# A change to a kernel

A Trainium2 kernel in raw Bass. Each change is traced through the code before it is run; then its result is given, and at the end why.

## The inputs

From the reference program:

~~~python
kernel_name = 'mk_gps_d2_gnn_r32_5e556d'
~~~

The reference program's inputs, by name, type and shape:

~~~text
x: float32 [3125, 256]
src: int32 [50000]
dst: int32 [50000]
edge_type_8: int32 [50000]
L0_gnn_W0: float32 [256, 512]
L0_gnn_b0: float32 [256]
L0_gnn_W1: float32 [256, 512]
L0_gnn_b1: float32 [256]
L0_mix_wq: float32 [256, 256]
L0_mix_bq: float32 [256]
L0_mix_wk: float32 [256, 256]
L0_mix_bk: float32 [256]
L0_mix_wv: float32 [256, 256]
L0_mix_bv: float32 [256]
L0_mix_wo: float32 [256, 256]
L0_mix_bo: float32 [256]
L0_ffn_Wr: float32 [256, 8]
L0_ffn_br: float32 [8]
L0_ffn_W1: float32 [8, 256, 256]
L0_ffn_b1: float32 [8, 256]
L0_ffn_g1: float32 [8, 256]
L0_ffn_be1: float32 [8, 256]
L0_ffn_m1: float32 [8, 256]
L0_ffn_v1: float32 [8, 256]
L0_ffn_W2: float32 [8, 256, 256]
L0_ffn_b2: float32 [8, 256]
L0_ffn_g2: float32 [8, 256]
L0_ffn_be2: float32 [8, 256]
L0_ffn_m2: float32 [8, 256]
L0_ffn_v2: float32 [8, 256]
L0_ffn_Wo: float32 [8, 256, 256]
L0_ffn_bo: float32 [8, 256]
L1_gnn_weight: float32 [8, 256, 256]
L1_gnn_bias: float32 [256]
L1_mix_w_qkv: float32 [256, 1536]
L1_mix_w_out: float32 [512, 256]
L1_mix_b_out: float32 [256]
L1_ffn_Wg: float32 [256, 8]
L1_ffn_bg: float32 [8]
L1_ffn_bias: float32 [8]
L1_ffn_W1: float32 [8, 256, 512]
L1_ffn_b1: float32 [8, 512]
L1_ffn_W2: float32 [8, 512, 256]
L1_ffn_b2: float32 [8, 256]
~~~

## The kernel

This version passes the check below. Parts that the changes do not touch are left out, as marked.

~~~python
from contextlib import ExitStack
import concourse.bass as bass
from concourse import mybir
P = 128
N = 3125
D = 256
E = 50000
NT = (N + P - 1) // P
LAST = N - (NT - 1) * P
GT = 4
NG = NT // GT
EP = 125
EC = E // EP
CH = 32
PART = 8
HOTS = 16
# ... lines 17 to 19 left out
TURNS = (NCH + CH - 1) // CH
SLOTS = TURNS * CH
ROW = D + 4
DS = D + 2
NE = 8
# ... lines 25 to 28 left out
COLS = 4
HCOLS = 2
CPT = 16
C0 = TURNS * CPT
# ... lines 33 to 42 left out
LN_EPS = 1e-5
BN_EPS = 1e-3
F32 = mybir.dt.float32
F16 = mybir.dt.float16
# ... lines 47 to 51 left out
ds = bass.ds
class Steps:
    def __init__(self, eng, sem):
        self.eng, self.sem, self.base = eng, sem, 0
        self.t = self.per = self.k = 0
    def did(self, ins):
        ins.then_inc(self.sem, 1)
        self.k += 1
    def count(self):
        return self.t * self.per + (self.base + self.k)
    def wait(self):
        self.eng.wait_ge(self.sem, self.count())
    def link(self, ins):
        self.did(ins)
        self.wait()
    def turn(self, t, per):
        if not self.per:
            self.base, self.k = self.base + self.k, 0
        assert not self.per or self.k == self.per, (self.k, self.per)
        self.t, self.per, self.k = t, per, 0
    def ended(self, turns):
        assert self.k == self.per, (self.k, self.per)
        self.base, self.t, self.per, self.k = self.base + turns * self.per, 0, 0, 0
def tiles(eng):
    with eng.Fori(0, NT // 2) as i:
        for s in range(2):
# ... lines 78 to 86 stand in the diff
    yield TURNS - 1, 1
def chunks(eng):
    yield 0, 0, 0, 0, 0
# ... lines 90 to 97 left out
def program(nc, T, out, stop=None):
    with ExitStack() as ctx:
        def sb(name, shape, dt=F32):
            return ctx.enter_context(nc.sbuf_tensor(name, shape, dt))
        def sem(name):
            return ctx.enter_context(nc.semaphore(name))
        def dram(name, shape):
            return nc.dram_tensor(name, shape, F32, kind="Internal").ap()
        bank = [ctx.enter_context(nc.psum_tensor(f"bank{i}", [P, 512], F32)) for i in range(8)]
# ... lines 107 to 110 left out
        ys = dram("ys", (XCH * P, D))
        X = sb("X", [P, (NT + 1) * D])
# ... lines 113 to 119 stand in the diff
        idxb = sb("idxb", [P, CH], I32)
        ident = sb("ident", [P, P])
        tri = sb("tri", [P, P])
        trin = sb("trin", [P, P])
        ones = sb("ones", [P, P])
# ... lines 125 to 127 left out
        iota16 = sb("iota16", [P, SLOTS], F16)
        bias = sb("bias", [P, 9, D])
        small = sb("small", [P, 384])
        WA = sb("WA", [P, 16384])
        RA = sb("RA", [P, 7296])
# ... lines 133 to 145 left out
        gw = [view(WA, 12288 + 1024 * i, (4, D)) for i in range(2)]
# ... lines 147 to 154 left out
        MP = view(AGG, 4608, (4, D))
# ... lines 156 to 158 left out
        bo_e = sb("bo_e", [NE, D])
# ... lines 160 to 168 left out
        oh = view(WA, 0, (NT, EC))
        pos = AGG[:, 400:800]
        scan = [AGG[:, 800:1200], AGG[:, 1200:1600]]
# ... lines 172 to 177 stand in the diff
        permA1 = [RA[:, 6192 + 128 * s:6320 + 128 * s].bitcast(F16) for s in range(HCOLS)]
        permR1 = [RA[:, 6448 + 208 * s:6656 + 208 * s].bitcast(F16) for s in range(HCOLS)]
# ... lines 180 to 187 left out
        mb = [RA[:, 2048 + 256 * s:2304 + 256 * s] for s in range(2)]
# ... lines 189 to 193 left out
        cT = [view(RA, 4656 + 512 * s, (4, P)) for s in range(2)]
        nb = [RA[:, 5680 + 256 * s:5936 + 256 * s] for s in range(2)]
        ho = [RA[:, 1024 + 2048 * s:3072 + 2048 * s] for s in range(2)]
# ... lines 197 to 199 left out
        rs = RA[:, 7168:7232]
# ... lines 201 to 204 left out
        rt = view(RA, 6144, (8, GT * NE))
        wT = RA[0:NE, 6400:6400 + GT * P]
# ... lines 207 to 209 left out
        logits, best = view(RA, 3600, (NT, NE)), view(RA, 3800, (NT, NE))
# ... lines 211 to 220 left out
        def xt(t):
            return X[:, ds(t * D, D)]
        consts = sem("consts")
        pool_step, dve_step, act_step = sem("pool_step"), sem("dve_step"), sem("act_step")
        phase = sem("phase")
        x_in = sem("x_in")
        edges_in = sem("edges_in")
        w_in = sem("w_in")
        stored = sem("stored")
        hall_stored = [sem(f"hall_stored{s}") for s in range(2)]
        out_stored = sem("out_stored")
        x_pad = sem("x_pad")
        xs_zeroed, scattered = sem("xs_zeroed"), sem("scattered")
        xs_in = [sem(f"xs_in{s}") for s in range(2)]
        ys_stored = [sem(f"ys_stored{s}") for s in range(2)]
        var_ready, std_ready = sem("var_ready"), sem("std_ready")
# ... lines 237 to 242 stand in the diff
        added = sem("added")
        class Barrier:
            def __init__(self, eng):
                self.eng, self.n = eng, 0
            def __call__(self):
                self.n += 1
                self.eng.drain().then_inc(phase, 1)
                self.eng.wait_ge(phase, 5 * self.n)
        S = {n: sem(n) for n in (
# ... lines 252 to 266 left out
        FREE, READY = 1, 3
        def wait_alone(eng, signal, value):
            if not isinstance(value, int):
                value = eng.to_reg(value)
                eng.wait_ge(consts, 6)
            eng.wait_ge(signal, value)
# ... lines 273 to 416 left out
        def _(dve):
# ... lines 418 to 422 left out
            def stats(n):
                with dve.Fori(0, NT) as t:
                    st.turn(t, 1)
                    st.did(dve.bn_stats(STAT[:, ds(t * 6, 6)], xt(t)))
# ... lines 427 to 442 stand in the diff
            st.did(dve.tensor_copy(iota[:, :], iotai[:, :]))
            st.did(dve.tensor_copy(iota16[:, :], iotai[:, :]))
# ... lines 445 to 477 left out
            def place(n):
# ... lines 479 to 505 left out
                st.link(dve.tensor_scalar(m[3], m[2], 1.0, float(P), ALU.add, ALU.mult))
                st.link(dve.tensor_tensor(g[0], m[3], f[1], ALU.add))
                st.did(dve.tensor_scalar(g[1], g[0], 11, None, ALU.logical_shift_right))
# ... lines 509 to 521 stand in the diff
                hif, lof, vf = RA[:, 3500:3500 + SLOTS], RA[:, 3916:3916 + SLOTS], RA[:, 4332:4332 + SLOTS]
# ... lines 523 to 529 left out
                st.link(dve.tensor_scalar(IDX[n][:, :], ri, -1.0, 0.0, ALU.add, ALU.max))
                st.link(dve.tensor_tensor(LOC[n][:, :], li, hif, ALU.subtract))
            dve.wait_ge(edges_in, 48)
# ... lines 533 to 539 stand in the diff
            for k in range(2):
                b, g, be, m, v = (bn[:, 5 * k + j, :] for j in range(5))
                dve.tensor_scalar(sc[:, 2 * k, :], v, BN_EPS, None, ALU.add).then_inc(var_ready, 1)
# ... lines 543 to 557 left out
            def onehots(n, i, q):
                for s in range(q * PART, (q + 1) * PART):
                    ins = dve.tensor_scalar(hot[:, s % HOTS, :], iota[:, 0:P], LOC[n][:, ds(i * CH + s, 1)], None, ALU.is_equal)
                ins.then_inc(hot_ready, 1)
            def aggregate(layer, dst, stride, cols, banks, work, after=None):
# ... lines 563 to 567 left out
                for i, here in turns(dve):
                    for s in range(CH):
# ... lines 570 to 578 left out
                        a = dst[:, ds(starts[s % LOADS], cols)]
                        dve.tensor_tensor(a, a, bank[banks[s % len(banks)]][:, 0:cols], ALU.add).then_inc(added, 1)
# ... lines 581 to 587 stand in the diff
                                indices(n, i + 1, q)
# ... lines 589 to 593 left out
            def kv_bias(t, s):
                dve.wait_ge(S["c1_p"], t + READY)
                dve.wait_ge(S["c1_kv"], t + FREE)
                p = bank[3]
                dve.tensor_tensor(kb[s], p[:, 0:D], bias[:, 0, :], ALU.add).then_inc(S["c1_kb"], 1)
                dve.tensor_tensor(vb[s][:, 0:D], p[:, D:2 * D], bias[:, 1, :], ALU.add).then_inc(S["c1_v"], 1)
# ... lines 600 to 604 left out
            def q_bias(t, s):
# ... lines 606 to 608 left out
                for m in range(2):
                    ins = dve.tensor_scalar(kb[s][:, m * P:(m + 1) * P], p[:, m * P:(m + 1) * P], bq[:, m:m + 1], 0.0,
# ... lines 611 to 615 left out
            def q_normalise(t, s):
# ... lines 617 to 620 left out
                dve.reciprocal(nr[s][:, NE:2 * NE], nr[s][:, 0:NE]).then_inc(S["c2_r"], 1)
                dve.wait_ge(S["c2_r"], t + 1)
                dve.wait_ge(S["c2_oT"], t + FREE)
# ... lines 624 to 626 left out
            def q_out(t, s):
                dve.wait_ge(S["c2_y"], t + READY)
                dve.tensor_tensor(xt(t), xt(t), bank[4][:, D:2 * D], ALU.add).then_inc(S["c2_x"], 1)
            def x_plus(t, s):
                dve.wait_ge(S["i_y"], t + READY)
                dve.wait_ge(added, t * UNIT + (SLOTS * 2 + 6 + 1 + PSB))
# ... lines 633 to 657 stand in the diff
            for h in range(2):
                for a in range(4):
# ... lines 660 to 662 left out
                                           bank[4 + h][r, hd * HEAD0:(hd + 1) * HEAD0]))
                    st.did(dve.tensor_copy(kvbd[r, h, D + hd:D + hd + 1], bank[4 + h][r, D:D + 1]))
            barrier()
            dense(0)
            st.did(dve.memset(AGG[:, :], 0.0))
            barrier()
            barrier()
            aggregate(1, AGG, DS, D, [0, 1], {3: q_bias, 5: q_feature, 9: q_normalise, 14: q_out})
# ... lines 671 to 673 left out
            dve.wait_ge(S["d_u"], 2 + 2 * NT)
            stats(4)
            barrier()
            def x_add(g, n_tiles, e, scale, psum_banks, sig_y, sig_acc, sig_b):
# ... lines 678 to 682 left out
                for j in range(n_tiles):
                    x_ = xt(g * GT + j)
# ... lines 685 to 696 stand in the diff
                st.link(dve.tensor_tensor(v[0], bank[6][:, 0:n].rearrange("p (t e) -> p t e", e=NE),
                                          gate_b[:, 0:1, :].to_broadcast([P, T_, NE]), ALU.add))
                st.link(dve.tensor_reduce(rt[:, 1, 0:T_], v[0], AX.X, ALU.max))
                dve.tensor_tensor(v[2], v[0], rt[:, 1, 0:T_].unsqueeze(2).to_broadcast([P, T_, NE]), ALU.subtract
                                  ).then_inc(S["f_rm"], 1)
                dve.wait_ge(S["f_re"], g + 1)
                st.link(dve.tensor_reduce(rt[:, 4, 0:T_], v[3], AX.X, ALU.add))
                st.link(dve.reciprocal(rt[:, 5, 0:T_], rt[:, 4, 0:T_]))
                dve.tensor_tensor(v[6], v[3], rt[:, 5, 0:T_].unsqueeze(2).to_broadcast([P, T_, NE]), ALU.mult
                                  ).then_inc(S["f_w"], 1)
                dve.wait_ge(S["f_wT"], g + 1)
                dve.tensor_copy(wT[:, 0:T_ * P], bank[7][0:NE, 0:T_ * P]).then_inc(S["f_wTs"], 1)
                dve.wait_ge(S["f_b"], g + 1)
                for j in range(T_):
# ... lines 711 to 716 stand in the diff
            dve.wait_ge(S["f_acc"], (NG + 1) * NE + 1)
# ... lines 718 to 725 left out
            norm(XN[:, 0:D], 0).then_inc(S["g_in"], 1)
            for t, s in tiles(dve):
                st.turn(t, 3)
                if not isinstance(t, int):
                    norm(XN[:, ds(t * ROW + ROW, D)], t + 1).then_inc(S["g_in"], 1)
# ... lines 731 to 747 stand in the diff
            st.did(dve.tensor_scalar(DT[0:64, :, 0:64], b1[0:64, :, 0:64], 1.0 / N, None, ALU.mult))
            dve.tensor_scalar(DT[64:P, :, 64:P], b1[64:P, :, 64:P], 1.0 / N, None, ALU.mult).then_inc(S["g_dtr"], 1)
            dve.wait_ge(S["g_mp"], 1)
            for h in range(2):
                ins = dve.tensor_copy(MP[:, 2 * h:2 * h + 2, :].rearrange("p a b -> p (a b)"), bank[2 + h][:, :])
            ins.then_inc(S["g_mps"], 1)
# ... lines 754 to 760 left out
            with dve.Fori(0, NT) as t:
                norm(XN[:, ds(t * ROW, D)], t).then_inc(S["r_in"], 1)
# ... lines 763 to 765 left out
            for t in range(NT):
                st.did(dve.max(best[:, t, :], logits[:, t, :]))
# ... lines 768 to 783 stand in the diff
            c = starts(2, NE, XSLOTS)
            st.did(dve.tensor_scalar(wexp[:, 0:XSLOTS], bank[1][:, 0:XSLOTS], float(NE - 1), float(WST), ALU.min, ALU.mult))
            st.did(dve.tensor_scalar(bexp[:, 0:XSLOTS], bank[1][:, 0:XSLOTS], float(NE - 1), float(BST), ALU.min, ALU.mult))
            for k in range(TOP):
                st.did(dve.memset(ipos[:, k * NT:(k + 1) * NT], float(DUMP + k * P)))
            st.wait()
# ... lines 790 to 812 left out
            for g in range(NT // OG):
                dve.wait_ge(gathered[g], 16 * (3 * TURNS + TOP * OG))
                for k in range(TOP):
                    for t in range(g * OG, (g + 1) * OG):
                        x_ = xt(t)
                        ins = dve.scalar_tensor_tensor(x_, yr[k][:, t, 0:D], MV[:, 2 + k, t:t + 1], x_, ALU.mult, ALU.add)
                        if (k, t) != (TOP - 1, g * OG + OG - 1):
                            st.did(ins)
                    if k < TOP - 1:
                        st.wait()
                ins.then_inc(S["x_done"], 1)
        @block.scalar
        def _(act):
            barrier = Barrier(act)
            for name, k in CREDIT["act"].items():
                act.sem_inc(S[name], k)
# ... lines 829 to 843 stand in the diff
                act.wait_ge(S["c1_T"], t + READY)
                act.wait_ge(S["c1_p"], t + FREE)
                act.copy(xT[s].rearrange("p a b -> p (a b)"), bank[2][:, 0:D]).then_inc(S["c1_xT"], 1)
            def k_exp(t, s):
                act.wait_ge(S["c1_kb"], t + 1)
                act.wait_ge(S["c1_kf"], t + FREE)
                act.activation(eb[s], kb[s], ACT.Exp).then_inc(S["c1_e"], 1)
            def q_in(t, s):
                wait_alone(act, S["c2_T"], t + FREE)
# ... lines 853 to 857 left out
            def q_exp(t, s):
                act.wait_ge(S["c2_qb"], t + 1)
                act.wait_ge(S["c2_qf"], t + FREE)
                for m in range(2):
                    ins = act.activation(eb[s][:, m * P:(m + 1) * P], bank[2][:, D + m * P:D + (m + 1) * P], ACT.Exp,
                                         bias=bq[:, m:m + 1])
                ins.then_inc(S["c2_e"], 1)
            def q_outT(t, s):
# ... lines 866 to 868 left out
            def attn_in(t, s):
# ... lines 870 to 872 left out
                act.wait_ge(S["i_y"], t + FREE)
                act.copy(xT[s].rearrange("p a b -> p (a b)"), bank[2][:, 0:D]).then_inc(S["i_xT"], 1)
            def dense(layer):
                o = NT * layer
                def load(t, s):
                    wait_alone(act, S["d_T"], t + (o + FREE))
                    act.copy(xin[s], XN[:, ds(t * ROW, D)]).then_inc(S["d_in"], 1)
                load(0, 0)
                for t, s in tiles(act):
                    if not isinstance(t, int):
                        load(t + 1, 1 - s)
# ... lines 884 to 907 stand in the diff
                        if first:
# ... lines 909 to 911 left out
                        else:
                            act.wait_ge(S["f_l2"], g * 16 + (2 * e + m + 4))
                            if m == 0:
                                act.wait_ge(S["f_y"], g * NE + (e + FREE))
                        act.activation(h[e % 2][:, m, 0:T_ * P], bank[(2 if first else 0) + m][:, 0:T_ * P], ACT.Relu,
# ... lines 917 to 937 stand in the diff
                    ins = act.activation(sq[:, k * 512:(k + 1) * 512], bank[6 + k][:, :], ACT.Square)
# ... lines 939 to 944 stand in the diff
                    act.wait_ge(S["g_h"], t * 4 + (q + 1 + 5))
# ... lines 946 to 956 stand in the diff
                wait_alone(act, S["i_T"], t + (NT + FREE))
                act.copy(xin[s], XN[:, ds(t * ROW, D)]).then_inc(S["i_in"], 1)
            gate_in(0, 0)
            for t, s in tiles(act):
                if not isinstance(t, int):
                    gate_in(t + 1, 1 - s)
                act.wait_ge(S["i_T"], t + (NT + READY))
# ... lines 964 to 970 stand in the diff
                act.wait_ge(S["e_l1"], d + FREE)
                act.copy(xT[s].rearrange("p a b -> p (a b)"), bank[s][:, 0:D]).then_inc(S["e_xT"], 1)
            x_T(0, 0)
            for c, s, before, now, after in chunks(act):
# ... lines 975 to 977 left out
                act.wait_ge(S["e_l2"], c + FREE)
                act.activation(hT[s].rearrange("p a b -> p (a b)"), bank[4 + s][:, :], ACT.Relu).then_inc(S["e_hT"], 1)
            barrier()
        @block.tensor
        def _(pe):
# ... lines 983 to 985 left out
            pe.sem_inc(perm_used, COLS)
            barrier()
            def close(b, start, stop):
# ... lines 989 to 996 stand in the diff
            def starts(n, rows, bins, slots):
# ... lines 998 to 1001 left out
                pe.matmul(b0[0:bins, 64:65], c, ones[0:rows, 0:1], start=True, stop=True).then_inc(prefix_ready, 1)
# ... lines 1003 to 1008 left out
            for n in range(2):
                starts(n, EP, NT, SLOTS)
                if n == 0:
                    pe.wait_ge(perm_ready, 1)
# ... lines 1013 to 1019 stand in the diff
                for k in range(src.shape[-1] // P):
                    mm = pe.transpose(dst[:, k * P:(k + 1) * P], src[:, k * P:(k + 1) * P], ident[:, :])
                return mm
            def kv_T(t, s):
                pe.wait_ge(S["c1_in"], t + READY)
                pe.wait_ge(S["c1_xT"], t + FREE + 1)
                transpose(bank[2], xin[s]).then_inc(S["c1_T"], 1)
            def kv_products(t, s):
                pe.wait_ge(S["c1_xT"], t + READY)
                pe.wait_ge(S["c1_v"], t + FREE + 1)
# ... lines 1030 to 1057 left out
            def q_outT(t, s):
# ... lines 1059 to 1070 left out
            def attn_out(t, s):
# ... lines 1072 to 1075 left out
                pe.matmul(bank[3][:, 0:D], ones[0:1, :], bias[0:1, 7, :], start=False, stop=True).then_inc(S["i_y"], 1)
            def aggregate(layer, cols, banks, work):
                for i, here in turns(pe):
                    for s in range(CH):
                        at = i * CH + (SLOTS * layer + s)
                        if s % PART == 0:
                            pe.wait_ge(hot_ready, (i + TURNS * layer) * (CH // PART) + (s // PART + 1))
                        pe.wait_ge(gathered[s], i * 16 + (TURNS * layer + 1) * 16)
                        pe.wait_ge(added, at + (1 + PSB - len(banks)))
                        pe.matmul(bank[banks[s % len(banks)]][:, 0:cols], hot[:, s % HOTS, :], ring[:, s, 0:cols],
                                  start=True, stop=True).then_inc(summed, 1)
                        beside(work, i, here, s)
# ... lines 1088 to 1102 stand in the diff
                inT(0, 0)
                for t, s in tiles(pe):
                    if not isinstance(t, int):
                        inT(t + 1, 1 - s)
# ... lines 1107 to 1114 stand in the diff
            aggregate(0, DS, [0, 1], {1: kv_T, 4: kv_products, 12: kv_sums})
            for h in range(2):
# ... lines 1117 to 1122 left out
            aggregate(1, D, [0, 1], {0: q_T, 2: q_products, 7: q_kv, 11: q_outT, 13: q_out})
            close(6, start=False, stop=True).then_inc(perm_done, 1)
# ... lines 1125 to 1131 stand in the diff
                for k in range(2):
                    for j in range(T_):
# ... lines 1134 to 1142 left out
                def first(e):
                    for m in range(2):
                        pe.wait_ge(S["f_h1"], g * 16 + (2 * e + m + FREE))
                        for k in range(2):
                            mm = pe.matmul(bank[2 + m][:, 0:W], w1[:, e, k, m * P:(m + 1) * P], xg[:, k, 0:W],
                                           start=(k == 0), stop=(k == 1))
                        mm.then_inc(S["f_l1"], 1)
                def second(e):
                    pe.wait_ge(S["f_h1"], g * 16 + (2 * e + 1 + READY))
                    for m in range(2):
                        pe.wait_ge(S["f_h2"], g * 16 + (2 * e + m + FREE))
                        for k in range(2):
                            mm = pe.matmul(bank[m][:, 0:W], w2[:, e, k, m * P:(m + 1) * P], h1[e % 2][:, k, 0:W],
                                           start=(k == 0), stop=(k == 1))
                        mm.then_inc(S["f_l2"], 1)
                def third(e):
                    pe.wait_ge(S["f_h2"], g * 16 + (2 * e + 1 + READY))
                    pe.wait_ge(S["f_acc"], g * NE + e + 1)
                    for j in range(T_):
                        for k in range(2):
# ... lines 1163 to 1186 stand in the diff
            pe.matmul(bank[1][:, :], zeros[:, 0:P], zeros[:, :], start=True, stop=False)
            def xn_T(t, s):
                pe.wait_ge(S["g_c"], t + 1)
                pe.wait_ge(S["g_xT"], t + FREE + 1)
                transpose(bank[0], xin[s]).then_inc(S["g_T"], 1)
            xn_T(0, 0)
            for t, s in tiles(pe):
# ... lines 1194 to 1200 left out
                                       start=(k == 0), stop=(k == 1))
                mm.then_inc(S["g_kvp"], 1)
# ... lines 1203 to 1209 stand in the diff
                                       start=(k == 0), stop=(k == 1))
                    mm.then_inc(S["g_h"], 1)
# ... lines 1212 to 1220 left out
            pe.wait_ge(S["g_hd"], 2 * NT + 1)
# ... lines 1222 to 1252 left out
            def second(d, s, start):
                pe.wait_ge(S["e_hT"], d + READY)
                pe.wait_ge(S["e_y"], d + FREE)
                for k in range(4):
                    mm = pe.matmul(bank[6 + s][:, 0:D], hT[s][:, k, :], WA[:, ds(start + (NE * WST + D * k), D)],
                                   start=(k == 0), stop=(k == 3))
                mm.then_inc(S["e_l2"], 1)
# ... lines 1260 to 1304 left out
~~~

## The check

Each version is built for the chip and then run in the instruction-level simulator with its race detector on. The run must end, and the outputs must be finite and agree with the reference within bounds. A version can fail by a data race, a semaphore race, a deadlock, NaN or inf, wrong values, a read of memory that it has not written, or a refusal by the build. The simulator fills memory that was never written with NaN and refuses most reads of bytes that still belong to an earlier tile.

## Change 1, to the kernel above

~~~diff
--- before.py
+++ after.py
@@ -78,9 +78,10 @@
             yield i * 2 + s, s
     yield NT - 1, 0
 def groups(eng):
-    with eng.Fori(0, NG) as g:
-        yield g, GT
-    yield NG, NT - NG * GT
+    with eng.Fori(0, NG - 1) as g:
+        yield g, GT, GT
+    yield NG - 1, GT, NT - NG * GT
+    yield NG, NT - NG * GT, 0
 def turns(eng):
     with eng.Fori(0, TURNS - 1) as i:
         yield i, 2
@@ -113,7 +114,7 @@
         XN = sb("XN", [P, NT * ROW])
         AGG = sb("AGG", [P, (NT + 1) * DS])
         STAT = sb("STAT", [P, NT * 6])
-        MV = sb("MV", [P, 8, NT])
+        MV = sb("MV", [P, 8, NT + 1])
         IDX = [sb(f"IDX{i}", [P, SLOTS], I32) for i in range(2)]
         LOC = [sb(f"LOC{i}", [P, SLOTS]) for i in range(2)]
         TIL = [sb(f"TIL{i}", [P, SLOTS], I32) for i in range(2)]
@@ -172,6 +173,8 @@
         tmpi = [AGG[:, 1600 + 400 * i:2000 + 400 * i].bitcast(I32) for i in range(5)]
         tmpf = [AGG[:, 3600 + 400 * i:4000 + 400 * i] for i in range(6)]
         moves = [AGG[:, 4400:6000], WA[:, 10368:11968]]
+        minus = [[AGG[:, 3600:4000], AGG[:, 4000:4400]], [IDX[1][:, 0:EC].bitcast(F32), LOC[1][:, 0:EC]]]
+        away = [RA[:, 6928 + 64 * s:6992 + 64 * s].bitcast(F16) for s in range(2)]
         edges = [RA[:, 400 * i:400 * i + 400].bitcast(I32) for i in range(3)]
         permA = [RA[:, 1200 + 128 * s:1328 + 128 * s].bitcast(F16) for s in range(COLS)]
         permR = [RA[:, 1712 + 208 * s:1920 + 208 * s].bitcast(F16) for s in range(COLS)]
@@ -237,6 +240,7 @@
         counts_ready, prefix_ready = sem("counts_ready"), sem("prefix_ready")
         nch_ready, chend_ready, ge_ready, til_ready = (sem(n) for n in ("nch_ready", "chend_ready", "ge_ready", "til_ready"))
         perm_ready, perm_used, perm_done = sem("perm_ready"), sem("perm_used"), sem("perm_done")
+        moves_ready, abs_ready, place_ready = sem("moves_ready"), sem("abs_ready"), sem("place_ready")
         idx_ready, hot_ready = sem("idx_ready"), sem("hot_ready")
         gathered = [sem(f"gathered{s}") for s in range(CH)]
         summed = sem("summed")
@@ -427,16 +431,16 @@
                 st.ended(NT)
                 st.wait()
                 f = STAT[:, :].rearrange("p (t c) -> p c t", c=6)
-                st.did(dve.tensor_tensor(MV[:, 2, :], f[:, 1, :], f[:, 4, :], ALU.add))
-                st.did(dve.tensor_tensor(MV[:, 3, :], f[:, 1, :], f[:, 4, :], ALU.subtract))
-                st.link(dve.tensor_tensor(MV[:, 4, :], f[:, 2, :], f[:, 5, :], ALU.add))
-                st.did(dve.tensor_scalar(MV[:, 0, :], MV[:, 2, :], 0.5, None, ALU.mult))
-                st.link(dve.scalar_tensor_tensor(MV[:, 5, :], MV[:, 3, :], 0.25, MV[:, 3, :], ALU.mult, ALU.mult))
-                st.link(dve.scalar_tensor_tensor(MV[:, 6, :], MV[:, 4, :], 1.0 / D, MV[:, 5, :], ALU.mult, ALU.add))
-                dve.tensor_scalar(MV[:, 7, :], MV[:, 6, :], LN_EPS, None, ALU.add).then_inc(var_ready, 1)
+                st.did(dve.tensor_tensor(MV[:, 2, 0:NT], f[:, 1, :], f[:, 4, :], ALU.add))
+                st.did(dve.tensor_tensor(MV[:, 3, 0:NT], f[:, 1, :], f[:, 4, :], ALU.subtract))
+                st.link(dve.tensor_tensor(MV[:, 4, 0:NT], f[:, 2, :], f[:, 5, :], ALU.add))
+                st.did(dve.tensor_scalar(MV[:, 0, 0:NT], MV[:, 2, 0:NT], 0.5, None, ALU.mult))
+                st.link(dve.scalar_tensor_tensor(MV[:, 5, 0:NT], MV[:, 3, 0:NT], 0.25, MV[:, 3, 0:NT], ALU.mult, ALU.mult))
+                st.link(dve.scalar_tensor_tensor(MV[:, 6, 0:NT], MV[:, 4, 0:NT], 1.0 / D, MV[:, 5, 0:NT], ALU.mult, ALU.add))
+                dve.tensor_scalar(MV[:, 7, 0:NT], MV[:, 6, 0:NT], LN_EPS, None, ALU.add).then_inc(var_ready, 1)
                 dve.wait_ge(std_ready, n)
-                st.link(dve.reciprocal(MV[:, 1, :], MV[:, 2, :]))
-                st.did(dve.scalar_tensor_tensor(MV[:, 4, :], MV[:, 0, :], -1.0, MV[:, 1, :], ALU.mult, ALU.mult))
+                st.link(dve.reciprocal(MV[:, 1, 0:NT], MV[:, 2, 0:NT]))
+                st.did(dve.scalar_tensor_tensor(MV[:, 4, 0:NT], MV[:, 0, 0:NT], -1.0, MV[:, 1, 0:NT], ALU.mult, ALU.mult))
             def norm(dst, t):
                 return dve.tensor_scalar(dst, xt(t), MV[:, 0, ds(t, 1)], MV[:, 1, ds(t, 1)], ALU.subtract, ALU.mult)
             dve.wait_ge(consts, 6)
@@ -509,13 +513,18 @@
                 st.link(dve.tensor_scalar(g[2], g[0], 2047, None, ALU.bitwise_and))
                 st.did(dve.tensor_copy(m[2], g[1]))
                 st.link(dve.tensor_copy(m[3], g[2]))
+                for k in range(2):
+                    ins = dve.tensor_scalar(minus[n][k][0:EP, :], m[2 + k], -1.0, None, ALU.mult)
+                ins.then_inc(moves_ready, 1)
+                dve.wait_ge(moves_ready, n + 1)
                 if n == 0:
                     st.link(dve.memset(z16, 0.0))
-            def column(n, c, free, A, R):
+            def column(n, c, free, A, R, shared):
                 q, r, hi, lo = (moves[n][0:EP, ds(c + EC * k, 1)] for k in range(4))
                 dve.wait_ge(perm_used, free)
-                dve.tensor_scalar(A[0:EP, 0:P], iota16[0:EP, 0:P], q, hi, ALU.is_equal, ALU.mult)
-                dve.tensor_scalar(A[0:EP, P:2 * P], iota16[0:EP, 0:P], q, lo, ALU.is_equal, ALU.mult)
+                if not shared:
+                    dve.tensor_scalar(A[0:EP, 0:P], iota16[0:EP, 0:P], q, hi, ALU.is_equal, ALU.mult)
+                    dve.tensor_scalar(A[0:EP, P:2 * P], iota16[0:EP, 0:P], q, lo, ALU.is_equal, ALU.mult)
                 dve.tensor_scalar(R[0:EP, :], iota16[0:EP, :], r, None, ALU.is_equal).then_inc(perm_ready, 1)
             def moved(n, bank_hi, bank_lo):
                 dve.wait_ge(perm_done, n + 1)
@@ -533,7 +542,7 @@
             place(0)
             with dve.Fori(0, EC // COLS) as i:
                 for s in range(COLS):
-                    column(0, i * COLS + s, i * COLS + (s + 1), permA[s], permR[s])
+                    column(0, i * COLS + s, i * COLS + (s + 1), permA[s], permR[s], s % 2 == 1)
             moved(0, bank[2], bank[3])
             place(1)
             dve.wait_ge(w_in, 16 * 21)
@@ -581,7 +590,7 @@
                         beside(work, i, here, s)
                         if layer < 2 and s % 2 and not (layer == 1 and here == 1):
                             c = i * CPT + (C0 * layer + s // 2)
-                            column(1, c, c + (EC + COLS - HCOLS + 1), permA1[s // 2 % HCOLS], permR1[s // 2 % HCOLS])
+                            column(1, c, c + (EC + COLS - HCOLS + 1), permA1[s // 2 % HCOLS], permR1[s // 2 % HCOLS], True)
                         if s % PART == PART - 1:
                             q = s // PART
                             if here == 2:
@@ -633,25 +642,24 @@
                 dve.tensor_tensor(xt(t), xt(t), bank[3][:, 0:D], ALU.add).then_inc(S["i_x"], 1)
             def dense(layer):
                 if layer == 0:
-                    st.link(dve.tensor_scalar(MV[:, 2, :], AGG[:, 0:NT * DS].rearrange("p (t c) -> p c t", c=DS)[:, D, :], 1.0,
+                    st.link(dve.tensor_scalar(MV[:, 2, 0:NT], AGG[:, 0:NT * DS].rearrange("p (t c) -> p c t", c=DS)[:, D, :], 1.0,
                                               None, ALU.max))
-                    st.link(dve.reciprocal(MV[:, 3, :], MV[:, 2, :]))
-                def mean(t, s):
-                    dve.wait_ge(S["d_T"], t + (NT * layer + FREE))
+                    st.did(dve.memset(MV[:, 3, NT:NT + 1], 0.0))
+                    st.link(dve.reciprocal(MV[:, 3, 0:NT], MV[:, 2, 0:NT]))
+                def mean(t, s, free):
+                    dve.wait_ge(S["d_T"], free)
                     dve.tensor_scalar(nb[s], AGG[:, ds(t * DS, D)], MV[:, 3, ds(t, 1)], None, ALU.mult).then_inc(S["d_nb"], 1)
-                mean(0, 0)
+                o = NT * layer
+                mean(0, 0, o + FREE)
+                mean(1, 1, o + FREE + 1)
                 for t, s in tiles(dve):
-                    st.turn(t, 1)
                     if not isinstance(t, int):
-                        mean(t + 1, 1 - s)
-                    dve.wait_ge(S["d_y"], t + (NT * layer + READY))
-                    st.did(dve.tensor_tensor(mb[s], bank[2 + s][:, 0:D], bias[:, 3 + layer, :], ALU.add))
-                    st.wait()
+                        mean(t + 2, s, t + (o + FREE + 2))
+                    dve.wait_ge(S["d_y"], t + (o + READY))
                     if layer == 0:
-                        dve.tensor_scalar(XN[:, ds(t * ROW, D)], mb[s], 0.0, None, ALU.max).then_inc(S["d_u"], 1)
+                        dve.tensor_scalar(XN[:, ds(t * ROW, D)], bank[2 + s][:, 0:D], 0.0, None, ALU.max).then_inc(S["d_u"], 1)
                     else:
-                        dve.scalar_tensor_tensor(xt(t), mb[s], 0.0, xt(t), ALU.max, ALU.add).then_inc(S["d_u"], 1)
-                st.ended(NT)
+                        dve.scalar_tensor_tensor(xt(t), bank[2 + s][:, 0:D], 0.0, xt(t), ALU.max, ALU.add).then_inc(S["d_u"], 1)
             st.link(dve.memset(AGG[:, :], 0.0))
             aggregate(0, AGG, DS, DS, [0, 1], {6: kv_bias, 9: k_feature})
             dve.wait_ge(S["kv_done"], 1)
@@ -685,12 +693,14 @@
                     ins = dve.scalar_tensor_tensor(x_, bank[psum_banks + j // 2][:, (j % 2) * D:(j % 2 + 1) * D],
                                                    scale[:, j * NE + e:j * NE + e + 1], x_, ALU.mult, ALU.add)
                 ins.then_inc(S[sig_acc], 1)
-            for g, T_ in groups(dve):
-                st.turn(g, 4)
+            def norm_group(g, n_tiles):
                 dve.wait_ge(S["f_T"], g + 1)
-                for j in range(T_):
+                for j in range(n_tiles):
                     ins = norm(xgin[:, j, :], g * GT + j)
                 ins.then_inc(S["f_in"], 1)
+            norm_group(0, GT)
+            for g, T_, next_T in groups(dve):
+                st.turn(g, 4)
                 dve.wait_ge(S["f_r"], g + 1)
                 n = T_ * NE
                 v = [rt[:, k, 0:n].rearrange("p (t e) -> p t e", e=NE) for k in range(8)]
@@ -711,6 +721,8 @@
                     x_ = xt(g * GT + j)
                     ins = dve.tensor_tensor(x_, x_, bank[6 + j // 2][:, (j % 2) * D:(j % 2 + 1) * D], ALU.add)
                 ins.then_inc(S["f_bx"], 1)
+                if next_T:
+                    norm_group(g + 1, next_T)
                 for e in range(NE):
                     x_add(g, T_, e, rt[:, 6, :], 4, "f_y", "f_acc", "f_bx")
             st.ended(NG + 1)
@@ -731,17 +743,17 @@
                 dve.wait_ge(S["g_sq"], t + 1)
                 st.link(dve.tensor_reduce(rs[:, 0:16], sq.rearrange("p (h e) -> p h e", e=HEAD1), AX.X, ALU.add))
                 dve.tensor_scalar(rs[:, 16:32], rs[:, 0:16], 1.0 / HEAD1, LN_EPS, ALU.mult, ALU.add).then_inc(S["g_var"], 1)
-                for q in range(2, 4):
-                    dve.wait_ge(S["g_h"], t * 4 + (q + 1 + 5))
-                    if q == 2:
-                        dve.wait_ge(hall_stored[s], t * 8 + (16 - 8 * s))
-                    dve.tensor_copy(ho[s][:, q * 512:(q + 1) * 512], bank[2 + q][:, :]).then_inc(S["g_hd"], 1)
                 dve.wait_ge(S["g_std"], t + 1)
                 st.link(dve.reciprocal(rs[:, 32:48], rs[:, 48:64]))
                 st.link(dve.tensor_tensor(rs[:, 0:8], rs[:, 32:40], rs[:, 40:48], ALU.mult))
                 dve.wait_ge(S["g_dt"], t + 1)
                 dve.tensor_tensor(kc.rearrange("p (h e) -> p h e", e=HEAD1), bank[6][:, :].rearrange("p (h e) -> p h e", e=HEAD1),
                                   rs[:, 0:8].unsqueeze(2).to_broadcast([P, NE, HEAD1]), ALU.mult).then_inc(S["g_kc"], 1)
+                for q in range(2, 4):
+                    dve.wait_ge(S["g_h"], t * 4 + (q + 1 + 5))
+                    if q == 2:
+                        dve.wait_ge(hall_stored[s], t * 8 + (16 - 8 * s))
+                    dve.tensor_copy(ho[s][:, q * 512:(q + 1) * 512], bank[2 + q][:, :]).then_inc(S["g_hd"], 1)
             st.ended(NT)
             dve.wait_ge(S["g_dt"], NT + 2)
             b1 = bank[1][:, :].rearrange("p (a b) -> p a b", b=P)
@@ -768,16 +780,16 @@
             st.wait()
             for t in range(NT):
                 st.did(dve.max_index(bestat[:, t, :], best[:, t, :], logits[:, t, :]))
-            dve.tensor_tensor(MV[:, 4, :], best[:, :, 1], best[:, :, 0], ALU.subtract).then_inc(S["r_d"], 1)
+            dve.tensor_tensor(MV[:, 4, 0:NT], best[:, :, 1], best[:, :, 0], ALU.subtract).then_inc(S["r_d"], 1)
             st.wait()
             for k in range(TOP):
                 st.did(dve.tensor_copy(chosen[:, k, :], bestat[:, :, k]))
             st.wait()
             st.link(dve.tensor_tensor(chosen[:, :, NT - 1], chosen[:, :, NT - 1], beyond[:, :].to_broadcast([P, TOP]), ALU.add))
             dve.wait_ge(S["r_e"], 1)
-            st.link(dve.tensor_scalar(MV[:, 6, :], MV[:, 5, :], 1.0, None, ALU.add))
-            st.link(dve.reciprocal(MV[:, 2, :], MV[:, 6, :]))
-            st.did(dve.tensor_tensor(MV[:, 3, :], MV[:, 2, :], MV[:, 5, :], ALU.mult))
+            st.link(dve.tensor_scalar(MV[:, 6, 0:NT], MV[:, 5, 0:NT], 1.0, None, ALU.add))
+            st.link(dve.reciprocal(MV[:, 2, 0:NT], MV[:, 6, 0:NT]))
+            st.did(dve.tensor_tensor(MV[:, 3, 0:NT], MV[:, 2, 0:NT], MV[:, 5, 0:NT], ALU.mult))
             items = chosen.rearrange("p k t -> p (k t)")
             for e in range(NE):
                 st.did(dve.tensor_scalar(mask[:, e, :], items, float(e), 0.0, ALU.is_equal, ALU.add, accum_out=small[:, e:e + 1]))
@@ -829,15 +841,31 @@
             def std(n, dst, src):
                 act.wait_ge(var_ready, n)
                 act.activation(dst, src, ACT.Sqrt).then_inc(std_ready, 1)
-            std(1, MV[:, 2, :], MV[:, 7, :])
-            barrier()
+            std(1, MV[:, 2, 0:NT], MV[:, 7, 0:NT])
+            barrier()
+            def column(n, c, free, count, A, y):
+                q, hi, lo = (moves[n][0:EP, ds(c + EC * k, 1)] for k in (0, 2, 3))
+                wait_alone(act, perm_used, free)
+                act.activation(y[0:EP, :], iota16[0:EP, 0:P], ACT.Abs, bias=q, scale=-1.0).then_inc(abs_ready, 1)
+                wait_alone(act, abs_ready, count)
+                act.activation(A[0:EP, 0:P], y[0:EP, :], ACT.Relu, bias=hi, scale=minus[n][0][0:EP, ds(c, 1)])
+                act.activation(A[0:EP, P:2 * P], y[0:EP, :], ACT.Relu, bias=lo, scale=minus[n][1][0:EP, ds(c, 1)]
+                               ).then_inc(place_ready, 1)
+            act.wait_ge(moves_ready, 1)
+            with act.Fori(0, EC // COLS) as i:
+                for s in range(1, COLS, 2):
+                    column(0, i * COLS + s, i * COLS + (s + 1), i * (COLS // 2) + (s // 2 + 1), permA[s], away[s // 2 % 2])
             std(2, sc[:, 1, :], sc[:, 0, :])
             std(3, sc[:, 3, :], sc[:, 2, :])
             barrier()
-            def gathering(work):
+            def gathering(layer, work):
                 for i, here in turns(act):
                     for s in range(CH):
                         beside(work, i, here, s)
+                        if layer < 2 and s % 2 and not (layer == 1 and here == 1):
+                            m = s // 2
+                            c = i * CPT + (C0 * layer + m)
+                            column(1, c, c + (EC + COLS - HCOLS + 1), c + (EC // 2 + 1), permA1[m % HCOLS], away[m % 2])
             def kv_in(t, s):
                 wait_alone(act, S["c1_T"], t + FREE)
                 act.copy(xin[s], XN[:, ds(t * ROW, D)]).then_inc(S["c1_in"], 1)
@@ -884,24 +912,22 @@
                     act.wait_ge(S["d_T"], t + (o + READY))
                     act.wait_ge(S["d_y"], t + (o + FREE))
                     act.copy(cT[s].rearrange("p a b -> p (a b)"), bank[s][:, :]).then_inc(S["d_cT"], 1)
-            gathering({0: kv_in, 1: k_exp})
+            gathering(0, {0: kv_in, 7: k_exp})
             barrier()
             dense(0)
             barrier()
             barrier()
-            gathering({0: q_in, 1: q_exp, 2: q_outT})
+            gathering(1, {0: q_in, 4: q_exp, 12: q_outT})
             barrier()
             dense(1)
-            std(4, MV[:, 2, :], MV[:, 7, :])
-            barrier()
-            for g, T_ in groups(act):
+            std(4, MV[:, 2, 0:NT], MV[:, 7, 0:NT])
+            barrier()
+            for g, T_, next_T in groups(act):
                 act.wait_ge(S["f_T"], g + 2)
                 act.wait_ge(S["f_l1"], g * 16 + 1)
                 for k in range(2):
                     ins = act.copy(xg[:, k, 0:T_ * P], bank[k][:, 0:T_ * P])
                 ins.then_inc(S["f_xT"], 1)
-                act.wait_ge(S["f_rm"], g + 1)
-                act.activation(rt[:, 3, 0:T_ * NE], rt[:, 2, 0:T_ * NE], ACT.Exp).then_inc(S["f_re"], 1)
                 def relu(e, first):
                     lay, h, l_, wait_free = (0, h1, "f_l1", "f_l2") if first else (1, h2, "f_l2", "f_y")
                     for m in range(2):
@@ -917,21 +943,27 @@
                                        bias=sc[:, 2 * lay + 1, 2 * e + m:2 * e + m + 1],
                                        scale=sc[:, 2 * lay, 2 * e + m:2 * e + m + 1]).then_inc(S["f_h1" if first else "f_h2"], 1)
                 relu(0, True)
+                act.wait_ge(S["f_rm"], g + 1)
+                act.activation(rt[:, 3, 0:T_ * NE], rt[:, 2, 0:T_ * NE], ACT.Exp).then_inc(S["f_re"], 1)
                 for e in range(NE):
                     if e + 1 < NE:
                         relu(e + 1, True)
                     relu(e, False)
-            std(5, MV[:, 2, :], MV[:, 7, :])
-            barrier()
-            def kv_xT(t, s):
+            std(5, MV[:, 2, 0:NT], MV[:, 7, 0:NT])
+            barrier()
+            def kv_in(t, s):
                 wait_alone(act, S["g_T"], t + FREE)
                 act.wait_ge(S["g_in"], t + READY)
                 act.copy(xin[s], XN[:, ds(t * ROW, D)]).then_inc(S["g_c"], 1)
+            def kv_xT(t, s):
                 act.wait_ge(S["g_T"], t + READY)
                 act.wait_ge(S["g_h"], t * 4 + 1)
                 act.copy(xT[s].rearrange("p a b -> p (a b)"), bank[0][:, 0:D]).then_inc(S["g_xT"], 1)
+            kv_in(0, 0)
             kv_xT(0, 0)
             for t, s in tiles(act):
+                if not isinstance(t, int):
+                    kv_in(t + 1, 1 - s)
                 act.wait_ge(S["g_kvp"], t + 1)
                 act.wait_ge(S["g_var"], t + 1)
                 for k in range(2):
@@ -939,6 +971,8 @@
                 ins.then_inc(S["g_sq"], 1)
                 act.wait_ge(S["g_dt"], t + 1)
                 act.copy(vc, bank[7][:, :]).then_inc(S["g_vc"], 1)
+                act.wait_ge(S["g_var"], t + 2)
+                act.activation(rs[:, 48:64], rs[:, 16:32], ACT.Sqrt).then_inc(S["g_std"], 1)
                 if not isinstance(t, int):
                     kv_xT(t + 1, 1 - s)
                 for q in range(2):
@@ -946,11 +980,9 @@
                     if q == 0:
                         act.wait_ge(hall_stored[s], t * 8 + (16 - 8 * s))
                     act.copy(ho[s][:, q * 512:(q + 1) * 512], bank[2 + q][:, :]).then_inc(S["g_ha"], 1)
-                act.wait_ge(S["g_var"], t + 2)
-                act.activation(rs[:, 48:64], rs[:, 16:32], ACT.Sqrt).then_inc(S["g_std"], 1)
-            barrier()
-            gathering({0: attn_in})
-            std(6, MV[:, 2, :], MV[:, 7, :])
+            barrier()
+            gathering(2, {0: attn_in})
+            std(6, MV[:, 2, 0:NT], MV[:, 7, 0:NT])
             barrier()
             def gate_in(t, s):
                 act.wait_ge(S["r_in"], t + 1)
@@ -964,7 +996,7 @@
                 act.wait_ge(S["i_y"], t + (NT + FREE))
                 act.copy(xT[s].rearrange("p a b -> p (a b)"), bank[s][:, 0:D]).then_inc(S["i_xT"], 1)
             act.wait_ge(S["r_d"], 1)
-            act.activation(MV[:, 5, :], MV[:, 4, :], ACT.Exp).then_inc(S["r_e"], 1)
+            act.activation(MV[:, 5, 0:NT], MV[:, 4, 0:NT], ACT.Exp).then_inc(S["r_e"], 1)
             barrier()
             def x_T(d, s):
                 act.wait_ge(S["e_T"], d + READY)
@@ -989,8 +1021,10 @@
                 for k in range(2):
                     mm = pe.matmul(bank[b + k][:, 0:SLOTS], z16[0:EP, :], iota16[0:EP, :], start=start, stop=stop)
                 return mm
-            def column(c, b, A, R):
+            def column(c, b, A, R, shared):
                 pe.wait_ge(perm_ready, c + 1)
+                if shared is not None:
+                    pe.wait_ge(place_ready, shared)
                 for k in range(2):
                     mm = pe.matmul(bank[b + k][:, 0:SLOTS], A[0:EP, k * P:(k + 1) * P], R[0:EP, :], start=False, stop=False)
                 mm.then_inc(perm_used, 1)
@@ -1013,7 +1047,7 @@
                     close(2, start=True, stop=False)
                     with pe.Fori(0, EC // COLS) as i:
                         for s in range(COLS):
-                            column(i * COLS + s, 2, permA[s], permR[s])
+                            column(i * COLS + s, 2, permA[s], permR[s], i * (COLS // 2) + (s // 2 + 1) if s % 2 else None)
                     close(2, start=False, stop=True).then_inc(perm_done, 1)
             barrier()
             def transpose(dst, src):
@@ -1088,15 +1122,17 @@
                         if layer < 2 and s % 2 and not (layer == 1 and here == 1):
                             if s > 1:
                                 m = s // 2 - 1
-                                column(i * CPT + (EC + C0 * layer + m), 6, permA1[m % HCOLS], permR1[m % HCOLS])
+                                column(i * CPT + (EC + C0 * layer + m), 6, permA1[m % HCOLS], permR1[m % HCOLS],
+                                       i * CPT + (EC // 2 + C0 * layer + m + 1))
                             if s == CH - 1:
                                 m = s // 2
-                                column(i * CPT + (EC + C0 * layer + m), 6, permA1[m % HCOLS], permR1[m % HCOLS])
+                                column(i * CPT + (EC + C0 * layer + m), 6, permA1[m % HCOLS], permR1[m % HCOLS],
+                                       i * CPT + (EC // 2 + C0 * layer + m + 1))
             def dense(layer):
                 o = NT * layer
                 def inT(t, s):
                     pe.wait_ge(S["d_in"], t + (o + READY))
-                    pe.wait_ge(S["d_nb"], t + (o + READY))
+                    pe.wait_ge(S["d_nb"], t + ((NT + 1) * layer + READY))
                     pe.wait_ge(S["d_cT"], t + (o + FREE))
                     transpose(bank[s], xin[s])
                     transpose(bank[s][:, D:2 * D], nb[s]).then_inc(S["d_T"], 1)
@@ -1107,8 +1143,9 @@
                     pe.wait_ge(S["d_cT"], t + (o + READY))
                     pe.wait_ge(S["d_u"], t + (o + FREE))
                     for k in range(4):
-                        mm = pe.matmul(bank[2 + s][:, 0:D], cT[s][:, k, :], gw[layer][:, k, :], start=(k == 0), stop=(k == 3))
-                    mm.then_inc(S["d_y"], 1)
+                        pe.matmul(bank[2 + s][:, 0:D], cT[s][:, k, :], gw[layer][:, k, :], start=(k == 0), stop=False)
+                    pe.matmul(bank[2 + s][:, 0:D], ones[0:1, :], bias[0:1, 3 + layer, :], start=False, stop=True
+                              ).then_inc(S["d_y"], 1)
             close(6, start=True, stop=False)
             for h in range(2):
                 pe.matmul(bank[4 + h][:, 0:D + 2], zeros[:, 0:P], zeros[:, 0:D + 2], start=True, stop=False)
@@ -1125,7 +1162,7 @@
             barrier()
             dense(1)
             barrier()
-            for g, T_ in groups(pe):
+            for g, T_, next_T in groups(pe):
                 W = T_ * P
                 pe.wait_ge(S["f_in"], g + 1)
                 pe.wait_ge(S["f_h2"], g * 16 + 2)
@@ -1163,24 +1200,26 @@
                             mm = pe.matmul(bank[4 + j // 2][:, (j % 2) * D:(j % 2 + 1) * D], h2[e % 2][:, k, j * P:(j + 1) * P],
                                            wo[:, e, k, :], start=(k == 0), stop=(k == 1))
                     mm.then_inc(S["f_y"], 1)
+                def gate_bias():
+                    pe.wait_ge(S["f_w"], g + 1)
+                    for j in range(T_):
+                        mm = pe.transpose(bank[7][0:NE, j * P:(j + 1) * P], rt[:, 6, j * NE:(j + 1) * NE], ident[:, :])
+                    mm.then_inc(S["f_wT"], 1)
+                    pe.wait_ge(S["f_wTs"], g + 1)
+                    for j in range(T_):
+                        mm = pe.matmul(bank[6 + j // 2][:, (j % 2) * D:(j % 2 + 1) * D], wT[:, j * P:(j + 1) * P], bo_e[:, :],
+                                       start=True, stop=True)
+                    mm.then_inc(S["f_b"], 1)
                 first(0)
-                pe.wait_ge(S["f_w"], g + 1)
-                for j in range(T_):
-                    mm = pe.transpose(bank[7][0:NE, j * P:(j + 1) * P], rt[:, 6, j * NE:(j + 1) * NE], ident[:, :])
-                mm.then_inc(S["f_wT"], 1)
-                pe.wait_ge(S["f_wTs"], g + 1)
-                for j in range(T_):
-                    mm = pe.matmul(bank[6 + j // 2][:, (j % 2) * D:(j % 2 + 1) * D], wT[:, j * P:(j + 1) * P], bo_e[:, :],
-                                   start=True, stop=True)
-                mm.then_inc(S["f_b"], 1)
-                for e in range(NE + 1):
-                    if 0 < e < NE:
-                        first(e)
-                    if e >= 1:
-                        if e < NE + 1:
-                            second(e - 1)
-                    if e >= 2:
-                        third(e - 2)
+                first(1)
+                second(0)
+                gate_bias()
+                for e in range(2, NE):
+                    first(e)
+                    second(e - 1)
+                    third(e - 2)
+                second(NE - 1)
+                third(NE - 2)
                 third(NE - 1)
             barrier()
             pe.wait_ge(S["wkv_c"], 1)
@@ -1203,7 +1242,7 @@
                 pe.wait_ge(S["g_ha"], t * 2 + 1)
                 pe.wait_ge(S["g_hd"], t * 2 + 1)
                 for q in range(4):
-                    if q == 1 and not isinstance(t, int):
+                    if q == 2 and not isinstance(t, int):
                         xn_T(t + 1, 1 - s)
                     for k in range(2):
                         mm = pe.matmul(bank[2 + q][:, :], xT[s][:, k, :], wr[:, k, q * 512:(q + 1) * 512],
~~~

### Trace

1. Diff, in order.
- `groups`: yields (g, T_, next_T): five looped trips, then 5 and 6.
- `MV`: NT+1 = 26 columns; full slices become `0:NT`.
- New views `minus`, `away`; semaphores `moves_ready`, `abs_ready`, `place_ready`.
- DVE `place` writes `minus`; `column` skips A when `shared`; ACT `column` writes A, in the prologue and in `gathering`; PE waits `place_ready`.
- `dense`: means run two tiles ahead, `mb` goes, bias becomes a PE matmul into bank 2+s, and `d_nb` counts NT+1 per layer.
- Experts: `norm_group` ahead, exp after `relu(0, True)`, `gate_bias` after `second(0)`.
- g stage: DVE `kc` before the `ho` copies, ACT `kv_in` split off, sqrt earlier, `xn_T` at q == 2.
- ACT work moves: k_exp to 7, q_exp to 4, q_outT to 12.

2. Constants. NT = 25, NG = 6, the last group has one tile. EC = 400. `permR1` has 208 words, or 416 fp16, so SLOTS = 416 and TURNS = 13. C0 = 208, and layer 1 skips its last turn: 208 + 12*16 = 400 columns, all of EC.

3. `minus[0]` is AGG 3600:4400, over tmpf[0] and tmpf[1]. The last printed use of `f[1]` is linked before the write. The next writer is `place(1)`, after `moved(0)` waits `perm_done`. PE raises that after all 400 columns, and each odd one waited `place_ready`, so the ACT reads are over. `minus[1]` lies in IDX[1] and LOC[1], columns 0:400 of 416. `moved(1)` rewrites those after the second `perm_done`. ACT reads them after a barrier that follows `place(1)`.

4. ACT arithmetic: y = |q - iota|, then Relu(hi - hi*y). At y = 0 it gives hi; at y >= 1 the argument is at most 0. hi is a right shift and lo is masked to 2047, exact in fp16. Bias and scale are [125,1] fp32 operands, legal for ScalarE. The Trainium skill's ScalarE page lists abs and relu as filler in every table set.

5. Counts of the prologue. s = 1 gives i*2+1, s = 3 gives i*2+2, ending at 200. PE waits the same values for odd s. Slot reuse is `perm_used >= c+1` with credit 4, meaning column c-4 is finished. Does y get overwritten too early? `away[0]` was last read by column c-4, whose `place_ready` PE awaited. For n = 1, `abs_ready >= c+201`, `perm_used >= c+403` means column c-2 finished, and `away[m % 2]` also repeats at c-2. PE waits 200 + C0*layer + 16i + m + 1, the same number.

6. Memory of `away`: RA 6928:7056. permR1 ends at 6864, rs starts at 7168. The placement of `z16` and some RA views is left out; the printed ones do not meet it.

7. Can the gather loops lock? ACT s=0 `kv_in` needs PE `kv_T` at s=1, and PE takes its first column at s=3. PE s=9 takes m=3, which ACT writes at s=7 after `k_exp`; that needs DVE s=6, which needs PE s=4 and s=6. DVE column m at s=2m+1 needs column m-2, done by PE at 2m-1. At s=31 PE takes m=14 and 15, and ACT needs only column 13 for m=15. Layer 1: PE s=13 `q_out` needs ACT s=12, which follows ACT column m=5 (needs column 3, PE s=9) and PE s=11. The last trip skips columns on DVE, ACT and PE alike. `beside` is left out; under any spacing consistent with these offsets the order runs forward.

8. `dense`. mean(0) and mean(1) precede the loop; trip t makes tile t+2, so t = 23 makes tile 25. AGG has 26 tiles; the extra MV word is memset and followed by a link that waits it. AGG's 26th block was zeroed earlier, and the product is unused. mean(t+2) waits d_T >= t+o+3, which with credit 2 is tile t's transpose, so `nb[s]` is free. PE waits `d_nb >= t + 26*layer + 3`: tile 0 of layer 1 needs 29, and layer 0 ends at 2+26 = 28. Correct.

9. Does `memset(AGG)` after `dense(0)` race with the read by mean(25, 1)? Nothing waits the 26th `d_nb`, and d_y for tile 24 only proves the max of tile 22. Both accesses are on DVE, read first and write later. The VectorE page says the queue is strict FIFO and the next op does not start until the pipe empties; its warning concerns read-after-write. A write after a finished input stream is not that case, though a stricter detector could object. The zeroed result is the same.

10. Bias and max: four matmuls, the first with start, then the K=1 bias row with stop; `attn_out` shows the same operands for `ones` and row 7. DVE then reads one PSUM operand, legal, and `d_u` follows that read, so PE's d_u wait protects the bank. The removed `st` links guarded only `mb`.

11. Experts. norm_group(g+1) waits f_T >= g+2, group g's transposes, so xgin is free. Does xgin now overlap live h1 or h2? Its view is left out; xg, h1, h2 and xgin total 1024+2048+2048+1024 = 6144 words, exactly below `rt`. It reads X tiles of group g+1, while x_add writes group g. Trip 5 makes group 6 with one tile; trip 6 makes none. Four links per turn still fit `st.turn(g, 4)`.

12. Order there: PE first(0), first(1) needs relu(0, True), which ACT now does before waiting f_rm. second(0) needs only that relu. gate_bias needs f_w, from DVE after exp; ACT reaches exp with first(0) done. Then ACT relu(1, True) and relu(0, False) find their l1 and l2 issued. The sequence of first, second and third equals the old one: e = 7 gives second(6), third(5), then second(7), third(6), third(7). Bank 7 is rewritten only after f_wTs, bank 6 after f_w.

13. g stage. ACT kv_in(t+1) waits tile t-1's transpose and DVE's norm, at the start of DVE's turn. DVE var follows g_sq, ACT sqrt waits g_var >= t+2, DVE kc waits g_std. xn_T(t+1) needs g_c (early) and g_xT of tile t. ACT kv_xT(t+1) then finds g_T, and h copies follow g_h. PE's h products need only the previous copies. rs 48:64 is rewritten after reciprocal t-1 was linked; rs 0:8 after g_std. ACT reads bank 6 before g_sq, DVE after. Three links match `st.turn(t, 3)`.

14. Space grows by 32 bytes per partition for MV; the other new names are views. `kv_in` is redefined only after its first use was traced.

15. Weighing. No printed line gives a certain fault. The riskiest new access is ACT's write to shared permA1 and `away`, closed by `perm_used >= c+403` together with PE's `place_ready` wait. Residual risks are the DVE write after read on AGG and hidden RA views. The forecast is a pass.

Verdict before the run: it passes the check (chance of passing: 77 in 100).

### Result

The version failed with a data race.

~~~text
RaceCondition: Single-core race (core 0)
WRITE(AGG) without proper synchronization with prior op READ(AGG) which is DVE instruction #2364, but this WRITE is only synchronized with DVE instructions through #2363.
Prior Instruction I-2819 : DVE TensorScalarPtr out=[dt.float32@RA_set+5936:[[7296, 128], [1, 256]]] in=[dt.float32@AGG_set:R[DVE_tmp_2824][[6708, 128], [1, 256]], dt.float32@MV_set:R[DVE_tmp_2830][[208, 128], [1, 1]]] op0=AluOpType.mult reverse0=False op1=AluOpType.bypass reverse1=False apply_transpose=False is_tensor_scalar_addr=False is_scalar_tensor_tensor=False is_tensor_tensor_scan=False negate_second_output=False  update:S[d_nb]++1
Current Instruction I-2846 : DVE Memset out=[dt.float32@AGG_set:[[6708, 128], [1, 6708]]] mode=Const constant=0  update:S[dve_step]++1
~~~

## Trying a fix

Step 9 names this pair: the READ of AGG, #2364, is the last look-ahead `mean(25, 1)`, writing `nb[1]` at RA 5936; the WRITE is `memset(AGG)`, covered only through #2363. A repair must wait for `d_nb` 28. At the end of `dense` it also covers layer 1.

~~~diff
--- before.py
+++ after.py
@@ -661,4 +661,5 @@
                     else:
                         dve.scalar_tensor_tensor(xt(t), bank[2 + s][:, 0:D], 0.0, xt(t), ALU.max, ALU.add).then_inc(S["d_u"], 1)
+                dve.wait_ge(S["d_nb"], 2 + (NT + 1) * (layer + 1))
             st.link(dve.memset(AGG[:, :], 0.0))
             aggregate(0, AGG, DS, DS, [0, 1], {6: kv_bias, 9: k_feature})
~~~

The PE wait of 3 for tile 0 implies a credit of 2, so the new waits are 28 and 54, reached exactly when 26 and 52 means have finished. Everything those means need is issued earlier, so no deadlock is added, and no memory is used. Later stages, the expert look-ahead and the reordered g stage, may still hide a second fault behind left-out waits and views; that is the main risk. Chance of passing: 80 in 100.

The patched version passed the check.

The run shows that the added waits clear the reported race, and the check found no second fault. The patched version was not run on a chip. The patch supplies the order that the check asks for and keeps the look-ahead; by the code, the results of the kernel are the same with and without it. Layer 1's wait is more order than needed, since a draining barrier follows; one wait before `memset(AGG)` would serve. The line that gives `d_nb` its credit is left out, so the try took the 2 from the waits. The run bears it out: with a smaller credit layer 0's wait for 28 could not end, and with a larger one it could pass before the last mean had finished. "A repair must wait for `d_nb` 28" is too strong: a wait on a DVE step issued after that mean, or leaving out the unused mean, would also serve.

## Why change 1 failed

The rule comes from the message: to the check, an AGG write needs a semaphore path from the earlier read's completion, or an explicit drain between the two, even on the same engine. A wait on a later DVE compute instruction's increment gives such a path too.

Before the change the last mean was tile 24. PE awaited it before the `d_y` that DVE waited for, and `st.wait()` in each trip also covered earlier DVE work.

A chip should see no harm, though this was not run. The product goes to `nb[1]`, which layer 1's `mean(1, 1, ...)` rewrites before any transpose uses it.

On a chip. Only the checker objects to this; by the code and the pages no harm to the result on a chip follows (not run).

The trace in hindsight. Step 9 found the exact pair and the exact gap ("Nothing waits the 26th `d_nb`"), then closed it with "the next op does not start until the pipe empties". It allowed that "a stricter detector could object", yet let queue order stand in for a wait. It also credited the strict FIFO to the VectorE page; the TensorE page gives it. The VectorE page adds that an instruction that is not held starts earlier, and the check is made by a detector, not by the chip.

The printed code showed the need: the kernel threads `st.link`, `st.wait` and `S[...]` waits between DVE instructions throughout, and step 8's own numbers, 27 for PE's last wait in layer 0 against 28 at its end, left one read uncovered.

Step 10 is also wrong that the removed links "guarded only `mb`". Awaiting a later DVE step covered the preceding DVE reads too, as the message's "through" suggests. Step 15 called this a residual risk, said that no printed line gives a certain fault and ranked ACT's writes to permA1 and `away` as riskier.

Step 11's sum of 6144 words does not establish where xgin lies; that view is not printed. It bears on no reported fault, and the patched version passed.

To carry over. When a prefetch is deepened so that it makes one extra, unused tile, see that some wait or explicit drain covers the extra tile's read before the source buffer is rewritten, since the check asks for one even on the same engine. The wait may be on that read's own increment or, for a read by a compute instruction, on the increment of a later compute instruction of the same engine. When `st.wait()` calls are removed, list the earlier reads that they also covered.
